# Dynamic-time-warping alignment, context expansion along the path, gated feed-forward layer

A Trainium2 kernel in raw Bass, and a series of changes to it. Each change is traced through the code, then its result is given.

The kernel normalises `x`, forms distances to the context with tensor-engine matmuls, and stages them in padded DRAM rows, from which `dring` is loaded with a skew. The vector engine runs the warping recurrence in a `Fori` of `STEPS` steps a trip, with 32 segments per batch on the partitions, while gpsimd turns `up_better` and `left_worse` into `choice` blocks, most of which the sync engine saves to `ch_scr`. A backward `Fori` over `tring` and `ering` walks the path from `choice` blocks, all but the last two of them reloaded, and the tensor and scalar engines sum it into `cnt`. The path then selects context rows, which are added to `x` before a gated feed-forward layer. All order between engines comes from hand-written semaphores such as `fwd_block`, `choice_ready` and `bwd_block`; `reg_a`, `reg_b` and `reg_c` are reused by successive phases.

## The inputs

The reference program's inputs, by name, type and shape:

~~~text
x: float32 [4, 1024, 512]
ctx_1024: float32 [4, 1024, 512]
L0_ffn_W_r: float32 [512, 512]
L0_ffn_W_k: float32 [512, 512]
L0_ffn_W_v: float32 [512, 512]
L0_ffn_mu_r: float32 [512]
L0_ffn_mu_k: float32 [512]
~~~

## The kernel

This version passes the check below.

~~~python
import concourse.bass as bass
from concourse import mybir
from contextlib import ExitStack
FP32 = mybir.dt.float32
BF16 = mybir.dt.bfloat16
ALU = mybir.AluOpType
ACT = mybir.ActivationFunctionType
B, N, C = 4, 1024, 512
P = 128
KC = C // P
SEG, W = P // B, N * B // P
SKEW = 2
PAD = SKEW * (SEG - 1)
TB = 68
STEPS = 2 * TB
NT = 1088
NBLK = NT // TB
PITCH = 1152
IB = 128
NIB = N // IB
JT = N // P
RR = 8
BIG = 1e30
DIAG, UP = 128.0, 129.0
MAGIC = 12582912.0
NTILE = B * N // P
GT = 4
NG = NTILE // GT
assert PAD <= NT - N and NT % STEPS == 0 and NT >= N + PAD and PITCH >= PAD + NT and STEPS % RR == 0 and TB % 2 == 0
def pair(buf, r, lo, hi):
    ring = buf.shape[1]
    r %= ring
    if r == ring - 1:
        return buf[:, ring - 1::-(ring - 1), lo:hi]
    return buf[:, r:r + 2, lo:hi]
def pair_down(buf, r):
    r %= buf.shape[1]
    return buf[:, r:r + 2, W - 1::-1]
def dtw_ffn_kernel(nc, x, ctx_in, w_r, w_k, w_v, mu_r, mu_k, out):
    with ExitStack() as es:
        def sb(name, shape, dt=FP32):
            return es.enter_context(nc.sbuf_tensor(name, shape, dt))
        def sem(name):
            return es.enter_context(nc.semaphore(name))
        d_scr = nc.dram_tensor("d_scratch", (B * N, PITCH), FP32, kind="Internal").ap()
        ch_scr = nc.dram_tensor("choice_scratch", (NBLK, P, TB * (W + 1)), BF16, kind="Internal").ap()
        cnt_scr = nc.dram_tensor("count_scratch", (2 * P, NT), FP32, kind="Internal").ap()
        reg_a = sb("reg_a", [P, KC * B * N])
        reg_b = sb("reg_b", [P, 12480])
        reg_c = sb("reg_c", [P, 18048])
        ident = sb("ident", [P, P])
        identb = sb("identb", [P, P], BF16)
        eps = sb("eps", [P, 1])
        tiny = sb("tiny", [P, 1])
        magic = sb("magic", [P, 2])
        mu = sb("mu", [P, 2, KC])
        omu = sb("omu", [P, 2, KC])
        iota1 = sb("iota1", [P, N])
        bsel = sb("bsel", [P, B])
        bsrow = sb("bsrow", [B, B, P])
        sqj = sb("sqj", [P, C])
        aa = sb("aa", [P, B])
        aaT = sb("aaT", [B, IB])
        bb = sb("bb", [P, NTILE])
        stat = sb("stat", [P, GT, 6])
        mv = sb("mv", [P, 2, GT, 2])
        sd = sb("sd", [P, 2, GT])
        rstd = sb("rstd", [P, 2, GT])
        rrow = sb("rrow", [P, RR, W + 2])
        mrow = sb("mrow", [P, RR, W + 1])
        padm = sb("padm", [P, TB], BF16)
        cmid = sb("cmid", [P, TB])
        path = sb("path", [P, 2, NIB, B])
        tpre = sb("tpre", [P, 2, N], BF16)
        def part(region, at, size, pattern=None, dt=FP32, **dims):
            a = region[:, at:at + size]
            if dt != FP32:
                a = a.bitcast(dt)
            return a.rearrange(pattern, **dims) if pattern else a
        xnT = part(reg_a, 0, KC * B * N, "p (k t) -> p k t", k=KC)
        wT = part(reg_a, 0, 3 * KC * C, "p (m k c) -> p m k c", m=3, k=KC)
        pm = part(reg_a, 6144, N * NIB, "p (a i j) -> p a i j", BF16, a=2, i=NIB)
        cun = part(reg_a, 14336, 2 * N, "p (q i) -> p q i", q=2)
        ctxn = part(reg_b, 0, B * C, "p (b c) -> p b c", b=B)
        ctxT = part(reg_b, 2048, KC * B * IB, "p (k t) -> p k t", k=KC)
        dstage = part(reg_b, 4096, 2 * JT * IB, "p (a g c) -> p a g c", a=2, g=JT)
        drelu = part(reg_b, 6144, JT * IB, "p (g c) -> p g c", g=JT)
        dring = part(reg_b, 7168, 2 * (W + 1) * TB, "p (a w t) -> p a w t", a=2, w=W + 1)
        tring = part(reg_b, 0, STEPS * (W + 1) // 2, "p (t w) -> p t w", BF16, t=STEPS)
        ering = part(reg_b, 2640, STEPS * (W + 2) // 2, "p (t w) -> p t w", BF16, t=STEPS)
        wnat = part(reg_b, 5360, KC * C, "p (a c) -> p a c", a=KC)
        cnt = part(reg_b, 10240, 2 * NT, "p (q t) -> p q t", q=2)
        ctxb = part(reg_b, 0, NIB * C, "p (i c) -> p i c", i=NIB)
        parts = part(reg_b, 4096, 3 * NIB * C // 2, "p (q i c) -> p q i c", BF16, q=3, i=NIB)
        xs = part(reg_c, 0, NTILE * C, "p (n c) -> p n c", n=NTILE)
        up_better = part(reg_c, 0, STEPS * W // 2, "p (t w) -> p t w", BF16, t=STEPS)
        left_worse = part(reg_c, 2176, STEPS * W // 2, "p (t w) -> p t w", BF16, t=STEPS)
        choice = part(reg_c, 4352, STEPS * (W + 1) // 2, "p (t w) -> p t w", BF16, t=STEPS)
        xg = part(reg_c, 0, 2 * GT * C, "p (a q c) -> p a q c", a=2, q=GT)
        xn2 = part(reg_c, 4096, GT * C, "p (q c) -> p q c", q=GT)
        xT = part(reg_c, 6144, KC * (C + 1), "p (k t) -> p k t", k=KC)
        shift = part(reg_c, 8200, 2 * C, "p (a t) -> p a t", a=2)
        xr = part(reg_c, 9224, KC * C, "p (k t) -> p k t", k=KC)
        xk = part(reg_c, 11272, KC * C, "p (k t) -> p k t", k=KC)
        kact = part(reg_c, 13320, KC * C, "p (k t) -> p k t", k=KC)
        sig = part(reg_c, 15368, 2 * C, "p (a t) -> p a t", a=2)
        rv = part(reg_c, 16392, 2 * C, "p (a t) -> p a t", a=2)
        krelu = part(reg_c, 17416, C)
        ps = [es.enter_context(nc.psum_tensor(f"ps{n}", [P, 512], FP32)) for n in range(8)]
        const_ready = sem("const_ready")
        pool_chain = sem("pool_chain")
        lanes_ready = sem("lanes_ready")
        x_loaded = [sem(f"x_loaded{g}") for g in range(NG)]
        choice_ready = sem("choice_ready")
        choice_written = [sem("choice_written0"), sem("choice_written1")]
        choice_loaded = [sem("choice_loaded0"), sem("choice_loaded1")]
        mu_loaded = sem("mu_loaded")
        w_loaded = sem("w_loaded")
        ctx_loaded = sem("ctx_loaded")
        pad_written = sem("pad_written")
        stats_ready = sem("stats_ready")
        sd_ready = sem("sd_ready")
        xn_ready = sem("xn_ready")
        xt_in_psum = sem("xt_in_psum")
        xt_ready = sem("xt_ready")
        bb_ready = sem("bb_ready")
        dve_step = sem("dve_step")
        ctxt_in_psum = sem("ctxt_in_psum")
        ctxt_ready = sem("ctxt_ready")
        aa_ready = sem("aa_ready")
        aat_in_psum = sem("aat_in_psum")
        aat_ready = sem("aat_ready")
        d_in_psum = sem("d_in_psum")
        d_relu_done = sem("d_relu_done")
        d_staged = sem("d_staged")
        d_written = [sem("d_written0"), sem("d_written1")]
        d_loaded = [sem("d_loaded0"), sem("d_loaded1")]
        fwd_block = sem("fwd_block")
        fwd_done = sem("fwd_done")
        bwd_block = sem("bwd_block")
        ring_free = sem("ring_free")
        w_in_psum = sem("w_in_psum")
        w_ready = sem("w_ready")
        cnt_in_psum = sem("cnt_in_psum")
        cnt_taken = sem("cnt_taken")
        cnt_rounded = sem("cnt_rounded")
        cnt_written = sem("cnt_written")
        cun_loaded = sem("cun_loaded")
        path_in_psum = sem("path_in_psum")
        path_ready = sem("path_ready")
        pm_ready = sem("pm_ready")
        ctxb_loaded = sem("ctxb_loaded")
        hi_ready = sem("hi_ready")
        rest_ready = sem("rest_ready")
        mid_ready = sem("mid_ready")
        lo_ready = sem("lo_ready")
        exp_in_psum = sem("exp_in_psum")
        xmid_ready = sem("xmid_ready")
        xg_loaded = [sem("xg_loaded0"), sem("xg_loaded1")]
        stats2_ready = sem("stats2_ready")
        sd2_ready = sem("sd2_ready")
        xn2_ready = sem("xn2_ready")
        t2_in_psum = sem("t2_in_psum")
        t2_ready = sem("t2_ready")
        border_ready = sem("border_ready")
        xk_ready = sem("xk_ready")
        xr_ready = sem("xr_ready")
        k_in_psum = sem("k_in_psum")
        k_relu_done = sem("k_relu_done")
        k_ready = sem("k_ready")
        r_in_psum = sem("r_in_psum")
        sig_ready = sem("sig_ready")
        v_in_psum = sem("v_in_psum")
        rv_ready = sem("rv_ready")
        y_ready = sem("y_ready")
        y_written = [sem("y_written0"), sem("y_written1")]
        x_h = x.rearrange("b (g q p) c -> (b g) p q c", q=GT, p=P)
        out_h = out.rearrange("b (g q p) c -> (b g) p q c", q=GT, p=P)
        ctx_h = ctx_in.rearrange("b (n p) c -> n p b c", p=P)
        ctxb_h = ctx_in.rearrange("b (n p) c -> b p n c", p=P)
        d_h = d_scr.rearrange("(b g p) c -> b p g c", b=B, p=P)
        block = es.enter_context(nc.Block())
        @block.sync
        def _(sp):
            with nc.allow_non_contiguous_dma("mu, one value in each row"):
                for m, h in enumerate((mu_r, mu_k)):
                    sp.dma_start(mu[:, m, :], h.rearrange("(k p) -> p k", p=P)).then_inc(mu_loaded, 16)
            sp.dma_start(ctxn, ctx_h[0]).then_inc(ctx_loaded, 16)
            for g in range(NG):
                sp.dma_start(xs[:, GT * g:GT * g + GT], x_h[g]).then_inc(x_loaded[g], 16)
            def load_ctx(n):
                sp.wait_ge(ctxt_in_psum, B * n)
                sp.wait_ge(aa_ready, B * n)
                sp.dma_start(ctxn, ctx_h[n]).then_inc(ctx_loaded, 16)
            load_ctx(1)
            at = 1
            sp.wait_ge(pad_written, 32)
            for k in range(NBLK):
                last = min(NIB - 1, (TB * k + TB - 1) // IB)
                while at < min(NIB - 1, last + 1):
                    at += 1
                    load_ctx(at)
                for a in range(2):
                    sp.wait_ge(d_written[a], 16 * (B // 2) * (last + 1))
                if k >= 2:
                    sp.wait_ge(fwd_block, k)
                for b in range(B):
                    src = bass.AP(d_scr.tensor, b * N * PITCH + PAD + TB * k,
                                  [[W * PITCH - SKEW, SEG], [PITCH, W], [1, TB]])
                    sp.dma_start(dring[SEG * b:SEG * b + SEG, k % 2, 0:W, :], src).then_inc(d_loaded[k % 2], 16)
                if k >= 2:
                    sp.wait_ge(choice_ready, k + 1)
                    sp.dma_start(ch_scr[k - 2], choice[:, TB * (k % 2):TB * (k % 2) + TB, :]
                                 .rearrange("p t w -> p (t w)")).then_inc(choice_written[k % 2], 16)
            sp.wait_ge(fwd_done, 1)
            for m, h in enumerate((w_r, w_k, w_v)):
                if m:
                    sp.wait_ge(w_in_psum, KC * m)
                sp.dma_start(wnat, h.rearrange("(a p) c -> p a c", p=P)).then_inc(w_loaded, 16)
            for a in range(2):
                sp.wait_ge(choice_written[a], 16 * (NBLK // 2 - 1))
            for k in range(2, NBLK):
                sp.wait_ge(bwd_block, k - 1)
                m = NBLK - 1 - k
                sp.dma_start(choice[:, TB * (m % 2):TB * (m % 2) + TB, :].rearrange("p t w -> p (t w)"),
                             ch_scr[m]).then_inc(choice_loaded[m % 2], 16)
            sp.wait_ge(cnt_rounded, 2 * NBLK)
            for q in range(2):
                sp.dma_start(cnt_scr[q * P:q * P + P, :], cnt[:, q, :]).then_inc(cnt_written, 16)
            sp.wait_ge(cnt_written, 32)
            for q in range(2):
                for b in range(B):
                    src = bass.AP(cnt_scr.tensor, (q * P + SEG * b) * NT, [[NT + SKEW, SEG], [1, N]])
                    sp.dma_start(cun[SEG * b:SEG * b + SEG, q, :], src).then_inc(cun_loaded, 16)
            sp.wait_ge(cnt_in_psum, 2 * NBLK)
            sp.wait_ge(w_in_psum, 3 * KC)
            sp.dma_start(ctxb, ctxb_h[0]).then_inc(ctxb_loaded, 16)
            for g in range(2):
                sp.dma_start(xg[:, g], x_h[g]).then_inc(xg_loaded[g], 16)
            for g in range(NG):
                b = g // 2
                if g % 2 == 0 and b + 1 < B:
                    sp.wait_ge(lo_ready, NIB * (b + 1))
                    sp.dma_start(ctxb, ctxb_h[b + 1]).then_inc(ctxb_loaded, 16)
                sp.wait_ge(y_ready, GT * (g + 1))
                sp.dma_start(out_h[g], xg[:, g % 2]).then_inc(y_written[g % 2], 16)
                if g + 2 < NG:
                    sp.wait_ge(y_written[g % 2], 16 * (g // 2 + 1))
                    sp.dma_start(xg[:, g % 2], x_h[g + 2]).then_inc(xg_loaded[g % 2], 16)
            for a in range(2):
                sp.wait_ge(y_written[a], 16 * NG // 2)
        @block.gpsimd
        def _(pool):
            steps = [0]
            def after(ins):
                steps[0] += 1
                ins.then_inc(pool_chain, 1)
                pool.wait_ge(pool_chain, steps[0])
            after(pool.memset(ident[:, :], 0.0))
            after(pool.affine_select(out=ident[:, :], in_=ident[:, :], compare_op=ALU.not_equal, fill=1.0,
                                     base=0, pattern=[[-1, P]], channel_multiplier=1))
            after(pool.tensor_copy(identb[:, :], ident[:, :]))
            after(pool.memset(bsrow[:, :, :], 0.0))
            after(pool.affine_select(out=bsrow[:, :, :], in_=bsrow[:, :, :], compare_op=ALU.not_equal, fill=1.0,
                                     base=0, pattern=[[-1, B], [0, P]], channel_multiplier=1))
            after(pool.memset(tiny[:, :], 1e-34))
            pool.memset(eps[:, :], 1e-5).then_inc(const_ready, 1)
            zeros = part(reg_b, 7168, W * (NT - N), "p (r c) -> p r c", r=W)
            after(pool.memset(zeros, 0.0))
            rows = d_scr.rearrange("(p r) c -> p r c", p=P)
            pool.dma_start(rows[:, :, 0:PAD], zeros[:, :, 0:PAD]).then_inc(pad_written, 16)
            pool.dma_start(rows[:, :, PAD + N:PAD + NT], zeros).then_inc(pad_written, 16)
            after(pool.memset(magic[:, 0:1], MAGIC))
            after(pool.memset(magic[:, 1:2], -MAGIC))
            after(pool.memset(bsel[:, :], 0.0))
            for b in range(B):
                after(pool.memset(bsel[SEG * b:SEG * b + SEG, b:b + 1], 1.0))
            after(pool.iota(iota1[:, :], pattern=[[1, N]], base=1, channel_multiplier=0,
                            allow_small_or_imprecise_dtypes=True))
            after(pool.memset(padm[:, :], UP))
            for b in range(B):
                q = padm[SEG * b:SEG * b + SEG, :]
                after(pool.affine_select(out=q, in_=q, compare_op=ALU.is_gt, fill=0.0, base=NT - TB - N + 1,
                                         pattern=[[1, TB]], channel_multiplier=-SKEW))
            pool.wait_ge(pad_written, 32)
            after(pool.memset(dring[:, :, W, :], 0.0))
            for b in range(B):
                q = dring[SEG * b:SEG * b + SEG, :, W, :]
                after(pool.affine_select(out=q, in_=q, compare_op=ALU.not_equal, fill=BIG, base=1 - SEG,
                                         pattern=[[0, 2], [0, TB]], channel_multiplier=1))
            pool.wait_ge(xt_in_psum, NTILE)
            pool.wait_ge(bb_ready, NTILE)
            pool.memset(choice[:, :, W:W + 1], 0.0).then_inc(lanes_ready, 1)
            pool.sem_inc(choice_ready, 2)
            for k in range(NBLK - 1):
                rows = slice(TB * (k % 2), TB * (k % 2) + TB)
                pool.wait_ge(fwd_block, k + 2)
                if k >= 2:
                    pool.wait_ge(choice_written[k % 2], 16 * (k // 2))
                after(pool.tensor_scalar(up_better[:, rows, :], up_better[:, rows, :], DIAG, None, ALU.add))
                pool.tensor_tensor(choice[:, rows, 0:W], up_better[:, rows, :], left_worse[:, rows, :],
                                   ALU.mult).then_inc(choice_ready, 1)
            for b in range(B):
                for i in range(NIB):
                    pool.wait_ge(hi_ready, NIB * b + i + 1)
                    pool.tensor_tensor(ctxb[:, i], ctxb[:, i], parts[:, 0, i], ALU.subtract).then_inc(rest_ready, 1)
                for i in range(NIB):
                    pool.wait_ge(mid_ready, NIB * b + i + 1)
                    pool.tensor_tensor(parts[:, 2, i], ctxb[:, i], parts[:, 1, i], ALU.subtract).then_inc(lo_ready, 1)
        @block.scalar
        def _(act):
            act.wait_ge(const_ready, 1)
            for g in range(NG + 1):
                if g < NG:
                    act.wait_ge(stats_ready, g + 1)
                    if g >= 2:
                        act.wait_ge(xn_ready, GT * (g - 1))
                    act.activation(sd[:, g % 2], mv[:, g % 2, :, 1], ACT.Sqrt, bias=eps[:, 0:1]).then_inc(sd_ready, 1)
                for n in range(GT * (g - 1), GT * g) if g else ():
                    act.wait_ge(xn_ready, n + 1)
                    if n:
                        act.wait_ge(bb_ready, n)
                    act.activation(sqj[:, :], xs[:, n], ACT.Square,
                                   accum_out=bb[:, n:n + 1]).then_inc(bb_ready, 1)
                    act.wait_ge(xt_in_psum, n + 1)
                    act.activation(xnT[:, :, P * n:P * n + P], ps[n % 2][:, :].rearrange("p (k t) -> p k t", k=KC),
                                   ACT.Copy).then_inc(xt_ready, 1)
            squares = 0
            act.wait_ge(bb_ready, NTILE)
            for n in range(NIB):
                act.wait_ge(ctx_loaded, 16 * (n + 1))
                if n:
                    act.wait_ge(aat_in_psum, n)
                for b in range(B):
                    if squares:
                        act.wait_ge(aa_ready, squares)
                    act.activation(sqj[:, :], ctxn[:, b], ACT.Square, accum_out=aa[:, b:b + 1]).then_inc(aa_ready, 1)
                    squares += 1
                if n:
                    act.wait_ge(d_in_psum, 2 * B * n)
                for b in range(B):
                    act.wait_ge(ctxt_in_psum, B * n + b + 1)
                    act.activation(ctxT[:, :, IB * b:IB * b + IB],
                                   ps[4 + b % 2][:, :].rearrange("p (k t) -> p k t", k=KC), ACT.Copy)\
                       .then_inc(ctxt_ready, 1)
                act.wait_ge(aat_in_psum, n + 1)
                act.activation(aaT[:, :], ps[6][0:B, 0:IB], ACT.Copy, scale=-0.5).then_inc(aat_ready, 1)
                for b in range(B):
                    o = B * n + b
                    if o:
                        act.wait_ge(d_staged, o)
                    for h in range(2):
                        act.wait_ge(d_in_psum, 2 * o + h + 1)
                        for q in range(4):
                            g = 4 * h + q
                            last = act.activation(drelu[:, g], ps[2 * (b % 2) + h][:, IB * q:IB * q + IB], ACT.Relu,
                                                  bias=bb[:, JT * b + g:JT * b + g + 1], scale=-2.0)
                        last.then_inc(d_relu_done, 1)
                    act.wait_ge(d_relu_done, 2 * (o + 1))
                    if o >= 2:
                        act.wait_ge(d_written[o % 2], 16 * (o // 2))
                    act.activation(dstage[:, o % 2], drelu, ACT.Sqrt, bias=tiny[:, 0:1]).then_inc(d_staged, 1)
                    act.wait_ge(d_staged, o + 1)
                    act.dma_start(d_h[b, :, :, PAD + IB * n:PAD + IB * n + IB], dstage[:, o % 2])\
                       .then_inc(d_written[o % 2], 16)
            for n in range(3 * KC):
                act.wait_ge(w_in_psum, n + 1)
                act.activation(wT[:, n // KC, :, P * (n % KC):P * (n % KC) + P],
                               ps[4 + n % 2][:, :].rearrange("p (k t) -> p k t", k=KC), ACT.Copy).then_inc(w_ready, 1)
            act.wait_ge(lanes_ready, 1)
            for k in range(NBLK):
                lo = NT - TB * (k + 1)
                act.wait_ge(cnt_in_psum, 2 * k + 1)
                act.activation(cnt[:, 0, lo:lo + TB], ps[2 * (k % 2)][:, 0:TB], ACT.Copy).then_inc(cnt_rounded, 1)
                act.wait_ge(cnt_in_psum, 2 * k + 2)
                if k:
                    act.wait_ge(cnt_rounded, 2 * k)
                act.activation(cmid[:, :], ps[2 * (k % 2) + 1][:, 0:TB], ACT.Identity, bias=magic[:, 0:1],
                               scale=1.0 / DIAG).then_inc(cnt_taken, 1)
                act.wait_ge(cnt_taken, k + 1)
                act.activation(cnt[:, 1, lo:lo + TB], cmid[:, :], ACT.Identity, bias=magic[:, 1:2])\
                   .then_inc(cnt_rounded, 1)
            def first_parts(b):
                act.wait_ge(ctxb_loaded, 16 * (b + 1))
                if b:
                    act.wait_ge(exp_in_psum, 2 * GT * b)
                for i in range(NIB):
                    act.activation(parts[:, 0, i], ctxb[:, i], ACT.Copy).then_inc(hi_ready, 1)
            def second_parts(b):
                for i in range(NIB):
                    act.wait_ge(rest_ready, NIB * b + i + 1)
                    act.activation(parts[:, 1, i], ctxb[:, i], ACT.Copy).then_inc(mid_ready, 1)
            def deviation(g):
                act.wait_ge(stats2_ready, g + 1)
                if g >= 2:
                    act.wait_ge(xn2_ready, GT * (g - 1))
                act.activation(sd[:, g % 2], mv[:, g % 2, :, 1], ACT.Sqrt, bias=eps[:, 0:1]).then_inc(sd2_ready, 1)
            act.wait_ge(cun_loaded, 128)
            first_parts(0)
            second_parts(0)
            deviation(0)
            for g in range(NG):
                act.wait_ge(border_ready, g + 1)
                for n in range(GT * g, GT * g + GT):
                    act.wait_ge(t2_in_psum, n + 1)
                    act.activation(xT[:, :, 1 + P * (n % GT):1 + P * (n % GT) + P],
                                   ps[2 + n % 2][:, :].rearrange("p (k t) -> p k t", k=KC), ACT.Copy)\
                       .then_inc(t2_ready, 1)
                if g + 1 < NG:
                    deviation(g + 1)
                more = g % 2 == 0 and g // 2 + 1 < B
                if more:
                    first_parts(g // 2 + 1)
                if g:
                    act.wait_ge(v_in_psum, GT * g)
                for n in range(KC * g, KC * g + KC):
                    act.wait_ge(k_in_psum, n + 1)
                    if n:
                        act.wait_ge(k_ready, n)
                    act.activation(krelu, ps[4 + n % 2][:, :], ACT.Relu).then_inc(k_relu_done, 1)
                    act.wait_ge(k_relu_done, n + 1)
                    act.activation(kact[:, n % KC], krelu, ACT.Square).then_inc(k_ready, 1)
                if more:
                    second_parts(g // 2 + 1)
                for n in range(GT * g, GT * g + GT):
                    act.wait_ge(r_in_psum, n + 1)
                    if n >= 2:
                        act.wait_ge(rv_ready, n - 1)
                    act.activation(sig[:, n % 2], ps[6][:, :], ACT.Sigmoid).then_inc(sig_ready, 1)
        @block.tensor
        def _(pe):
            pe.wait_ge(const_ready, 1)
            for n in range(NTILE):
                pe.wait_ge(xn_ready, n + 1)
                if n >= 2:
                    pe.wait_ge(xt_ready, n - 1)
                for k in range(KC):
                    last = pe.transpose(ps[n % 2][:, P * k:P * k + P], xs[:, n, P * k:P * k + P],
                                        ident[:, :])
                last.then_inc(xt_in_psum, 1)
            pe.wait_ge(xt_ready, NTILE)
            for n in range(NIB):
                pe.wait_ge(ctx_loaded, 16 * (n + 1))
                for b in range(B):
                    if B * n + b >= 2:
                        pe.wait_ge(ctxt_ready, B * n + b - 1)
                    for k in range(KC):
                        last = pe.transpose(ps[4 + b % 2][:, P * k:P * k + P], ctxn[:, b, P * k:P * k + P],
                                            ident[:, :])
                    last.then_inc(ctxt_in_psum, 1)
                pe.wait_ge(aa_ready, B * (n + 1))
                if n:
                    pe.wait_ge(aat_ready, n)
                pe.transpose(ps[6][0:B, 0:IB], aa[:, :], ident[:, :]).then_inc(aat_in_psum, 1)
                pe.wait_ge(ctxt_ready, B * (n + 1))
                pe.wait_ge(aat_ready, n + 1)
                for b in range(B):
                    for h in range(2):
                        o = 2 * (B * n + b) + h
                        if o >= 4:
                            pe.wait_ge(d_relu_done, o - 3)
                        for q in range(4):
                            dst = ps[2 * (b % 2) + h][:, IB * q:IB * q + IB]
                            j = N * b + P * (4 * h + q)
                            for k in range(KC):
                                pe.matmul(dst, xnT[:, k, j:j + P], ctxT[:, k, IB * b:IB * b + IB],
                                          start=(k == 0), stop=False)
                            last = pe.matmul(dst, bsrow[:, b, :], aaT[:, :], start=False, stop=True)
                        last.then_inc(d_in_psum, 1)
            for n in range(3 * KC):
                pe.wait_ge(w_loaded, 16 * (n // KC + 1))
                if n >= 2:
                    pe.wait_ge(w_ready, n - 1)
                for k in range(KC):
                    last = pe.transpose(ps[4 + n % 2][:, P * k:P * k + P], wnat[:, n % KC, P * k:P * k + P],
                                        ident[:, :])
                last.then_inc(w_in_psum, 1)
            pe.wait_ge(d_relu_done, 2 * B * NIB)
            pe.sem_inc(ring_free, 1)
            for k in range(NBLK):
                pe.wait_ge(bwd_block, k + 1)
                if k >= 2:
                    pe.wait_ge(cnt_rounded, 2 * (k - 1))
                at = TB * (k % 2)
                for q, (ring, first) in enumerate(((tring, 0), (ering, 1))):
                    for j in range(W):
                        rows = ring[:, at + TB - 1:at - 1 if at else None:-1, first + j]
                        last = pe.matmul(ps[2 * (k % 2) + q][:, 0:TB], identb[:, :], rows,
                                         start=(j == 0), stop=(j == W - 1))
                    last.then_inc(cnt_in_psum, 1)
                pe.wait_ge(cnt_in_psum, 2 * (k + 1))
                pe.sem_inc(ring_free, 1)
            pe.wait_ge(lanes_ready, 1)
            pe.wait_ge(w_ready, 3 * KC)
            pe.wait_ge(cun_loaded, 128)
            for q in range(2):
                for i in range(NIB):
                    last = pe.matmul(ps[4][:, (NIB * q + i) * B:(NIB * q + i + 1) * B],
                                     cun[:, q, P * i:P * i + P], bsel[:, :], start=True, stop=True)
            last.then_inc(path_in_psum, 1)
            def expand(g):
                b = g // 2
                pe.wait_ge(pm_ready, NIB * (b + 1))
                pe.wait_ge(lo_ready, NIB * (b + 1))
                for n in range(GT * g, GT * g + GT):
                    if n >= 2:
                        pe.wait_ge(xmid_ready, n - 1)
                    j = P * (n % JT)
                    for q in range(3):
                        for i in range(NIB):
                            last = pe.matmul(ps[n % 2][:, :], pm[:, b % 2, i, j:j + P], parts[:, q, i],
                                             start=(q == i == 0), stop=(q == 2 and i == NIB - 1))
                    last.then_inc(exp_in_psum, 1)
            pe.wait_ge(path_ready, 1)
            expand(0)
            for g in range(NG):
                for n in range(GT * g, GT * g + GT):
                    pe.wait_ge(xn2_ready, n + 1)
                    if n >= 2:
                        pe.wait_ge(t2_ready, n - 1)
                    for k in range(KC):
                        last = pe.transpose(ps[2 + n % 2][:, P * k:P * k + P], xn2[:, n % GT, P * k:P * k + P],
                                            ident[:, :])
                    last.then_inc(t2_in_psum, 1)
                if g + 1 < NG:
                    expand(g + 1)
                pe.wait_ge(xk_ready, g + 1)
                for n in range(KC * g, KC * g + KC):
                    if n >= 2:
                        pe.wait_ge(k_relu_done, n - 1)
                    m = P * (n % KC)
                    for c in range(KC):
                        last = pe.matmul(ps[4 + n % 2][:, :], wT[:, 1, c, m:m + P], xk[:, c],
                                         start=(c == 0), stop=(c == KC - 1))
                    last.then_inc(k_in_psum, 1)
                pe.wait_ge(xr_ready, g + 1)
                for n in range(GT * g, GT * g + GT):
                    t = P * (n % GT)
                    if n:
                        pe.wait_ge(sig_ready, n)
                    for c in range(KC):
                        last = pe.matmul(ps[6][:, :], xr[:, c, t:t + P], wT[:, 0, c, :],
                                         start=(c == 0), stop=(c == KC - 1))
                    last.then_inc(r_in_psum, 1)
                    pe.wait_ge(k_ready, KC * (g + 1))
                    if n:
                        pe.wait_ge(rv_ready, n)
                    for c in range(KC):
                        last = pe.matmul(ps[7][:, :], kact[:, c, t:t + P], wT[:, 2, c, :],
                                         start=(c == 0), stop=(c == KC - 1))
                    last.then_inc(v_in_psum, 1)
        @block.vector
        def _(dve):
            steps = [0]
            def after(ins):
                steps[0] += 1
                ins.then_inc(dve_step, 1)
                dve.wait_ge(dve_step, steps[0])
            def stats(src, g, ready):
                for q in range(GT):
                    last = dve.bn_stats(stat[:, q], src[:, q])
                after(last)
                for q in range(GT):
                    last = dve.bn_aggr(mv[:, g % 2, q], stat[:, q])
                steps[0] += 1
                last.then_inc(dve_step, 1)
                dve.wait_ge(dve_step, steps[0])
                dve.sem_inc(ready, 1)
            def normalise(dst, src, g, sd_sem, ready):
                dve.wait_ge(sd_sem, g + 1)
                after(dve.reciprocal(rstd[:, g % 2], sd[:, g % 2]))
                for q in range(GT):
                    dve.tensor_scalar(dst[:, q], src[:, q], mv[:, g % 2, q, 0:1], rstd[:, g % 2, q:q + 1],
                                      ALU.subtract, ALU.mult).then_inc(ready, 1)
            dve.wait_ge(const_ready, 1)
            dve.wait_ge(mu_loaded, 32)
            after(dve.tensor_scalar(omu[:, :, :], mu[:, :, :], -1.0, 1.0, ALU.mult, ALU.add))
            for g in range(NG + 1):
                if g < NG:
                    dve.wait_ge(x_loaded[g], 16)
                    stats(xs[:, GT * g:GT * g + GT], g, stats_ready)
                if g:
                    tiles = xs[:, GT * (g - 1):GT * g]
                    normalise(tiles, tiles, g - 1, sd_ready, xn_ready)
            after(dve.memset(rrow[:, :, :], BIG))
            after(dve.memset(mrow[:, :, :], BIG))
            for b in range(B):
                after(dve.memset(rrow[SEG * b:SEG * b + 1, RR - 1, 0:1], 0.0))
            dve.wait_ge(lanes_ready, 1)
            dve.sem_clear(dve_step)
            with dve.Fori(0, NT // STEPS) as it:
                for t in range(STEPS):
                    r = t % RR
                    if t % TB == 0:
                        dve.wait_ge(d_loaded[t // TB], it * (16 * B) + 16 * B)
                    if t:
                        dve.wait_ge(dve_step, 4 * t - 1)
                    if t % TB == 2:
                        dve.wait_ge(choice_ready, it * 2 + t // TB + 1)
                    if t % TB == 3:
                        dve.sem_inc(fwd_block, 1)
                    dve.tensor_tensor(mrow[:, r, 0:W], rrow[:, (r - 1) % RR, 1:W + 1], rrow[:, (r - 1) % RR, 0:W],
                                      ALU.min).then_inc(dve_step, 1)
                    dve.stream_shuffle(rrow[:, (r + 1) % RR, 0:1], rrow[:, (r - 1) % RR, W + 1:W + 2],
                                       [SEG - 1] + list(range(SEG - 1))).then_inc(dve_step, 1)
                    dve.wait_ge(dve_step, 4 * t + 1)
                    dve.tensor_tensor_scan(rrow[:, r, 1:W + 2], mrow[:, r, :], dring[:, t // TB, :, t % TB],
                                           rrow[:, r, 0:1], ALU.min, ALU.add).then_inc(dve_step, 1)
                    if t % 2 == 0:
                        dve.tensor_tensor(pair_down(up_better, t - 2), pair(rrow, r - 3, 1, W + 1),
                                          pair(rrow, r - 3, 0, W), ALU.is_lt).then_inc(dve_step, 1)
                    else:
                        dve.tensor_tensor(pair_down(left_worse, t - 3), pair(mrow, r - 3, 0, W),
                                          pair(rrow, r - 3, 0, W), ALU.is_le).then_inc(dve_step, 1)
                dve.wait_ge(dve_step, 4 * STEPS)
                dve.sem_clear(dve_step)
            dve.wait_ge(choice_written[1], 16 * (NBLK // 2 - 1))
            dve.scalar_tensor_tensor(choice[:, TB:STEPS, 0:W], up_better[:, TB:STEPS, :], DIAG,
                                     left_worse[:, TB:STEPS, :], ALU.add, ALU.mult).then_inc(dve_step, 1)
            for a in range(2):
                dve.wait_ge(d_written[a], 16 * B * NIB // 2)
            dve.memset(tring[:, 0:1, 0:W], 1.0).then_inc(dve_step, 1)
            dve.memset(tring[:, :, W:W + 1], 1.0).then_inc(dve_step, 1)
            dve.memset(ering[:, 0:SKEW, :], 0.0).then_inc(dve_step, 1)
            dve.memset(ering[:, STEPS - 1:STEPS, :], 0.0).then_inc(dve_step, 1)
            dve.wait_ge(dve_step, 5)
            dve.tensor_tensor(choice[:, TB:STEPS, 0:W], choice[:, TB:STEPS, 0:W],
                              padm[:, :].unsqueeze(2).broadcast_to([P, TB, W]), ALU.max).then_inc(dve_step, 1)
            for b in range(B):
                dve.memset(tring[SEG * b:SEG * b + 1, :, W:W + 1], 0.0).then_inc(dve_step, 1)
            dve.wait_ge(dve_step, 6 + B)
            dve.wait_ge(choice_ready, NBLK + 1)
            for a in range(2):
                dve.sem_inc(choice_loaded[a], 16)
            dve.sem_inc(fwd_done, 1)
            dve.sem_clear(dve_step)
            with dve.Fori(0, NT // STEPS) as it:
                for u in range(STEPS):
                    if u:
                        dve.wait_ge(dve_step, 3 * u)
                    if u % TB == 0:
                        dve.wait_ge(choice_loaded[(u // TB + 1) % 2], it * 16 + 16)
                        if u:
                            dve.sem_inc(bwd_block, 1)
                    if u % TB == TB - 3:
                        dve.wait_ge(ring_free, it * 2 + (u // TB + 1))
                    dve.tensor_tensor_scan(ering[:, u, 1:W + 2], choice[:, STEPS - 1 - u, :], tring[:, u, :],
                                           ering[:, u, 0:1], ALU.max, ALU.mult).then_inc(dve_step, 1)
                    dve.stream_shuffle(ering[:, (u + 1) % STEPS, 0:1], ering[:, (u - 1) % STEPS, W + 1:W + 2],
                                       list(range(1, SEG)) + [0]).then_inc(dve_step, 1)
                    dve.wait_ge(dve_step, 3 * u + 1)
                    dve.scalar_tensor_tensor(tring[:, (u + 1) % STEPS, 0:W], ering[:, u, 1:W + 1], DIAG,
                                             ering[:, u, 0:W], ALU.is_gt, ALU.logical_or).then_inc(dve_step, 1)
                dve.wait_ge(dve_step, 3 * STEPS)
                dve.sem_inc(bwd_block, 1)
                dve.sem_clear(dve_step)
            steps[0] = 0
            dve.wait_ge(path_in_psum, 1)
            after(dve.tensor_copy(path[:, :, :, :].rearrange("p q i b -> p (q i b)"), ps[4][:, 0:2 * NIB * B]))
            dve.sem_inc(path_ready, 1)
            def build(b):
                if b >= 2:
                    dve.wait_ge(exp_in_psum, 2 * GT * (b - 1))
                for i in range(NIB):
                    if NIB * b + i >= 2:
                        dve.wait_ge(pm_ready, NIB * b + i - 1)
                    after(dve.tensor_scalar(tpre[:, i % 2], iota1[:, :], path[:, 1, i, b:b + 1], None, ALU.is_ge))
                    dve.scalar_tensor_tensor(pm[:, b % 2, i], iota1[:, :], path[:, 0, i, b:b + 1], tpre[:, i % 2],
                                             ALU.is_le, ALU.mult).then_inc(pm_ready, 1)
            def mid(g):
                dve.wait_ge(xg_loaded[g % 2], 16 * (g // 2 + 1))
                for n in range(GT * g, GT * g + GT):
                    dve.wait_ge(exp_in_psum, n + 1)
                    dve.tensor_tensor(xg[:, g % 2, n % GT], xg[:, g % 2, n % GT], ps[n % 2][:, :], ALU.add)\
                       .then_inc(xmid_ready, 1)
                dve.wait_ge(xmid_ready, GT * (g + 1))
                stats(xg[:, g % 2], g, stats2_ready)
                if g:
                    dve.wait_ge(t2_in_psum, GT * g)
                normalise(xn2, xg[:, g % 2], g, sd2_ready, xn2_ready)
            def border(g):
                if g % 2 == 0:
                    after(dve.memset(xT[:, :, 0:1], 0.0))
                else:
                    after(dve.tensor_copy(xT[:, :, 0:1], xT[:, :, C:C + 1]))
                dve.sem_inc(border_ready, 1)
            build(0)
            mid(0)
            border(0)
            for g in range(NG):
                dve.wait_ge(t2_ready, GT * (g + 1))
                for m, dst, used, ready in ((1, xk, k_in_psum, xk_ready), (0, xr, r_in_psum, xr_ready)):
                    if g:
                        dve.wait_ge(used, GT * g)
                    for c in range(KC):
                        after(dve.tensor_scalar(shift[:, c % 2], xT[:, c, 0:C], omu[:, m, c:c + 1], None, ALU.mult))
                        after(dve.scalar_tensor_tensor(dst[:, c], xT[:, c, 1:C + 1], mu[:, m, c:c + 1], shift[:, c % 2],
                                                       ALU.mult, ALU.add))
                    dve.sem_inc(ready, 1)
                if g + 1 < NG:
                    border(g + 1)
                    mid(g + 1)
                if g % 2 == 0 and g // 2 + 1 < B:
                    build(g // 2 + 1)
                for n in range(GT * g, GT * g + GT):
                    dve.wait_ge(sig_ready, n + 1)
                    dve.wait_ge(v_in_psum, n + 1)
                    dve.tensor_tensor(rv[:, n % 2], ps[7][:, :], sig[:, n % 2], ALU.mult).then_inc(rv_ready, 1)
                    dve.wait_ge(rv_ready, n + 1)
                    dve.tensor_tensor(xg[:, g % 2, n % GT], xg[:, g % 2, n % GT], rv[:, n % 2], ALU.add)\
                       .then_inc(y_ready, 1)
_INS = ["x", "ctx_1024", "L0_ffn_W_r", "L0_ffn_W_k", "L0_ffn_W_v", "L0_ffn_mu_r", "L0_ffn_mu_k"]
def kernel(**inputs):
    import numpy as _np
    import concourse.bacc as _bacc
    from concourse import mybir as _mybir
    from concourse.bass_utils import run_bass_kernel_spmd as _run
    nc = _bacc.Bacc("TRN2", target_bir_lowering=False, num_devices=1)
    arrays, args = {}, []
    for name in _INS:
        a = _np.ascontiguousarray(inputs[name])
        arrays[f"in_{name}"] = a
        args.append(nc.dram_tensor(f"in_{name}", a.shape, _mybir.dt.from_np(a.dtype), kind="ExternalInput").ap())
    out = nc.dram_tensor("out_y", (4, 1024, 512), _mybir.dt.float32, kind="ExternalOutput").ap()
    dtw_ffn_kernel(nc, *args, out)
    return _run(nc, [arrays], core_ids=[0]).results[0]["out_y"]
~~~

## The check

Each version is built for the chip and then run in the instruction-level simulator with its race detector on. The run must end, and the outputs must be finite and agree with the reference within bounds. A version can fail by a data race (a PSUM bank conflict among them), a semaphore race, a deadlock, NaN or inf, wrong values, a read of memory that it has not written, or a refusal by the build. The simulator fills memory that was never written with NaN and refuses most reads of bytes that still belong to an earlier tile.

## Change 1, to the kernel above

~~~diff
--- before.py
+++ after.py
@@ -619,7 +619,7 @@
                                      left_worse[:, TB:STEPS, :], ALU.add, ALU.mult).then_inc(dve_step, 1)
             for a in range(2):
                 dve.wait_ge(d_written[a], 16 * B * NIB // 2)
-            dve.memset(tring[:, 0:1, 0:W], 1.0).then_inc(dve_step, 1)
+            dve.memset(tring[:, 0:1, :], 1.0).then_inc(dve_step, 1)
             dve.memset(tring[:, :, W:W + 1], 1.0).then_inc(dve_step, 1)
             dve.memset(ering[:, 0:SKEW, :], 0.0).then_inc(dve_step, 1)
             dve.memset(ering[:, STEPS - 1:STEPS, :], 0.0).then_inc(dve_step, 1)
~~~

The change widens the memset of row 0 of `tring` from lanes `0:W` to all `W + 1` lanes. Two things are to be checked: whether the write of lane `W` in row 0 is ordered against the next memset, of `tring[:, :, W:W + 1]`, and whether the zeros at partitions `SEG * b` are written after both memsets.

`tring` has `W + 1` = 33 lanes a row, so the widened memset writes lanes 0 to 32 of row 0. The line after it, `dve.memset(tring[:, :, W:W + 1], 1.0)`, writes lane 32 of all 136 rows, row 0 included. Both run on the vector engine and each increments `dve_step`, but no `wait_ge` stands between them. The Trainium skill's VectorE page says that the drain between two Vector instructions is a start-to-start gap and no data-visibility fence. Lane 32 of row 0 in `reg_b` is therefore written twice with no order between the writes, which is a data race.

The zeros come later. `dve_step` was cleared at the end of the forward loop; `scalar_tensor_tensor` and four memsets raise it to 5, and `dve.wait_ge(dve_step, 5)` precedes the loop that zeroes partitions `SEG * b`. That place holds.

Both memsets store 1.0, so a chip would hold the same byte values in either order. Only the check's ordering rule is broken, and it is broken at the second memset.

Verdict: it fails with a data race.

Result: the version failed with a data race.

~~~text
RaceCondition: Single-core race (core 0)
WRITE(reg_b) without proper synchronization with prior op WRITE(reg_b) which is DVE instruction #4465, but this WRITE is only synchronized with DVE instructions through #4463.
Prior Instruction I-7499 : DVE Memset wait:S[d_written1]>=256 out=[dt.bfloat16@reg_b_set:[[24960, 128], [1, 33]]] mode=Const constant=16256  update:S[dve_step]++1
Current Instruction I-7500 : DVE Memset out=[dt.bfloat16@reg_b_set+32:[[24960, 128], [33, 136]]] mode=Const constant=16256  update:S[dve_step]++1
~~~

## Change 2, to the kernel above

~~~diff
--- before.py
+++ after.py
@@ -9,24 +9,24 @@
 P = 128
 KC = C // P
 SEG, W = P // B, N * B // P
-SKEW = 2
+SKEW = 3
 PAD = SKEW * (SEG - 1)
-TB = 68
+TB = 80
 STEPS = 2 * TB
-NT = 1088
+NT = 1120
 NBLK = NT // TB
-PITCH = 1152
+PITCH = 1216
 IB = 128
 NIB = N // IB
 JT = N // P
-RR = 8
+RR = 16
 BIG = 1e30
 DIAG, UP = 128.0, 129.0
 MAGIC = 12582912.0
 NTILE = B * N // P
 GT = 4
 NG = NTILE // GT
-assert PAD <= NT - N and NT % STEPS == 0 and NT >= N + PAD and PITCH >= PAD + NT and STEPS % RR == 0 and TB % 2 == 0
+assert NT % STEPS == 0 and NT >= N + PAD and PITCH >= PAD + NT and STEPS % RR == 0 and TB % 2 == 0
 def pair(buf, r, lo, hi):
     ring = buf.shape[1]
     r %= ring
~~~

The change sets `SKEW` to 3, enlarges `TB`, `NT`, `PITCH` and `RR`, and drops `PAD <= NT - N` from the assert. Two things are to be checked: whether each `stream_shuffle` delivers the neighbouring segment's edge value with a delay of `SKEW` steps, and whether `up_better`, `left_worse` and `choice` occupy disjoint parts of `reg_c` at the new `STEPS`.

The step `[W * PITCH - SKEW, SEG]` gives segment s column t − 3s at step t. The forward shuffle copies row `(r - 1) % RR` into row `(r + 1) % RR`, a fixed delay of two steps. Segment s at step t − 1 holds column t − 1 − 3s, while segment s + 1 at step t + 1 needs column t − 2 − 3s. The edge is one column off, so values would be wrong; outputs are compared only once the run ends.

In `reg_c`, `up_better` now takes 160 · 32 / 2 = 2560 words from 0, but `left_worse` still starts at 2176, which is row 136 of `up_better`. At t = 138 of the first trip, `pair_down(up_better, t - 2)` writes rows 136 and 137, which are rows 0 and 1 of `left_worse`.

Gpsimd's block 0 multiply reads `left_worse` rows 0 to 79, released by `fwd_block` reaching 2 at t = 83. In this trip the vector engine waits for `choice_ready` at 1 and 2 only, both met by `pool.sem_inc(choice_ready, 2)`. Nothing holds the write at t = 138 behind that read: a data race during the run, met first.

Verdict: it fails with a data race.

Result: the version failed with a data race.

~~~text
RaceCondition: Single-core race (core 0)
WRITE(reg_c) without proper synchronization with prior op READ(reg_c) which is Pool instruction #36, but this WRITE is only synchronized with Pool instructions through #34.
Prior Instruction I-365 :  PL TensorTensor wait:S[pool_chain]>=26 out=[dt.bfloat16@reg_c_set+8704:[[36096, 128], [33, 80], [1, 32]]] in=[dt.bfloat16@reg_c_set:[[36096, 128], [1, 2560]], dt.bfloat16@reg_c_set+4352:[[36096, 128], [1, 2560]]] op=AluOpType.mult  update:S[choice_ready]++1
Current Instruction I-7326 : DVE TensorTensor out=[dt.bfloat16@reg_c_set+4383:[[36096, 128], [32, 2], [-1, 32]]] in=[dt.float32@rrow_set+239:[[544, 128], [34, 2], [1, 32]], dt.float32@rrow_set+238:[[544, 128], [34, 2], [1, 32]]] op=AluOpType.is_lt  update:S[dve_step]++1
~~~

## Change 3, to the kernel above

~~~diff
--- before.py
+++ after.py
@@ -112,7 +112,7 @@
         lanes_ready = sem("lanes_ready")
         x_loaded = [sem(f"x_loaded{g}") for g in range(NG)]
         choice_ready = sem("choice_ready")
-        choice_written = [sem("choice_written0"), sem("choice_written1")]
+        choice_written = sem("choice_written")
         choice_loaded = [sem("choice_loaded0"), sem("choice_loaded1")]
         mu_loaded = sem("mu_loaded")
         w_loaded = sem("w_loaded")
@@ -211,15 +211,14 @@
                 if k >= 2:
                     sp.wait_ge(choice_ready, k + 1)
                     sp.dma_start(ch_scr[k - 2], choice[:, TB * (k % 2):TB * (k % 2) + TB, :]
-                                 .rearrange("p t w -> p (t w)")).then_inc(choice_written[k % 2], 16)
+                                 .rearrange("p t w -> p (t w)")).then_inc(choice_written, 16)
             sp.wait_ge(fwd_done, 1)
             for m, h in enumerate((w_r, w_k, w_v)):
                 if m:
                     sp.wait_ge(w_in_psum, KC * m)
                 sp.dma_start(wnat, h.rearrange("(a p) c -> p a c", p=P)).then_inc(w_loaded, 16)
-            for a in range(2):
-                sp.wait_ge(choice_written[a], 16 * (NBLK // 2 - 1))
             for k in range(2, NBLK):
+                sp.wait_ge(choice_written, 16 * (NBLK - 2))
                 sp.wait_ge(bwd_block, k - 1)
                 m = NBLK - 1 - k
                 sp.dma_start(choice[:, TB * (m % 2):TB * (m % 2) + TB, :].rearrange("p t w -> p (t w)"),
@@ -296,7 +295,7 @@
                 rows = slice(TB * (k % 2), TB * (k % 2) + TB)
                 pool.wait_ge(fwd_block, k + 2)
                 if k >= 2:
-                    pool.wait_ge(choice_written[k % 2], 16 * (k // 2))
+                    pool.wait_ge(choice_written, 16 * (k - 1))
                 after(pool.tensor_scalar(up_better[:, rows, :], up_better[:, rows, :], DIAG, None, ALU.add))
                 pool.tensor_tensor(choice[:, rows, 0:W], up_better[:, rows, :], left_worse[:, rows, :],
                                    ALU.mult).then_inc(choice_ready, 1)
@@ -614,7 +613,7 @@
                                           pair(rrow, r - 3, 0, W), ALU.is_le).then_inc(dve_step, 1)
                 dve.wait_ge(dve_step, 4 * STEPS)
                 dve.sem_clear(dve_step)
-            dve.wait_ge(choice_written[1], 16 * (NBLK // 2 - 1))
+            dve.wait_ge(choice_written, 16 * (NBLK - 2))
             dve.scalar_tensor_tensor(choice[:, TB:STEPS, 0:W], up_better[:, TB:STEPS, :], DIAG,
                                      left_worse[:, TB:STEPS, :], ALU.add, ALU.mult).then_inc(dve_step, 1)
             for a in range(2):
~~~

The change merges the two `choice_written` semaphores into one, rewrites the waits as running totals, and moves sync's wait into its reload loop. Two things are to be checked: whether gpsimd's wait for `16 * (k - 1)` passes only after the write to `ch_scr[k - 2]` has finished, and whether `16 * (NBLK - 2)` covers every write before `choice` is overwritten or reloaded.

Sync issues the write to `ch_scr[k - 2]` in pass k and the four `dring` loads of block k + 1 afterwards, on the same queue. Outer sizes 128 and 32 spread each DMA over all 16 engines. The Trainium skill's DMA page says that each engine's semaphore increment lands only after that engine's earlier writes. In block k + 1 the vector engine waits for `it * (16 * B) + 16 * B` on `d_loaded`. That is every load of this parity issued so far, since the next needs a `fwd_block` posted in block k + 2. At step 3 it then posts `fwd_block` = k + 2.

Gpsimd waits for exactly that before `16 * (k - 1)`. By then writes 0 to k − 2 have landed with all their increments, so early increments from write k − 1 cannot stand in for them.

The loop for k = 2 to 15 issues 14 writes, and 16 · 14 = 224 = `16 * (NBLK - 2)` is the whole sum. The vector engine waits for it before writing `choice[:, TB:STEPS, 0:W]`, sync before every reload. The last write needs `choice_ready` at 16, supplied by gpsimd's blocks 0 to 13, so no circle forms.

Verdict: it passes the check.

Result: the version passed the check.

## Change 4, on top of change 3

~~~diff
--- before.py
+++ after.py
@@ -618,7 +618,7 @@
                                      left_worse[:, TB:STEPS, :], ALU.add, ALU.mult).then_inc(dve_step, 1)
             for a in range(2):
                 dve.wait_ge(d_written[a], 16 * B * NIB // 2)
-            dve.memset(tring[:, 0:1, 0:W], 1.0).then_inc(dve_step, 1)
+            dve.memset(tring[:, 0:1, :], 1.0).then_inc(dve_step, 1)
             dve.memset(tring[:, :, W:W + 1], 1.0).then_inc(dve_step, 1)
             dve.memset(ering[:, 0:SKEW, :], 0.0).then_inc(dve_step, 1)
             dve.memset(ering[:, STEPS - 1:STEPS, :], 0.0).then_inc(dve_step, 1)
~~~

With `choice_written` already a single semaphore, the change extends the memset of `tring[:, 0:1, 0:W]` to the whole row. Two things are to be checked: whether the memsets of `tring[:, 0:1, :]` and `tring[:, :, W:W + 1]` are ordered where they share bytes, and whether the wait for `dve_step` at 5 still covers both before lane `W` is zeroed.

With W = 32, `tring[:, 0:1, :]` names lanes 0 to 32 of row 0, and `tring[:, :, W:W + 1]` names lane 32 of rows 0 to 135. They share lane 32 of row 0 on every partition. In the version it starts from, the first memset stopped at lane 31 and the two were disjoint. The waits above them, on `choice_written` and `d_written`, concern DMAs and are passed before the first memset is issued. Between the memsets there is only `.then_inc(dve_step, 1)`, which signals a completion that nobody waits for there.

The Trainium skill's VectorE page denies that the drain between back-to-back Vector instructions is a data-visibility fence. The second write to that lane of `reg_b` is thus unordered with the first: a data race.

The wait at 5 does cover both. One `scalar_tensor_tensor` and four memsets make five increments from the cleared `dve_step`, and the zeroing of lane `W` follows that wait. It stands too late to part the memsets from each other. As each stores 1.0, a chip would end with the same contents; the fault is against the check's rule.

Verdict: it fails with a data race.

Result: the version failed with a data race.

~~~text
RaceCondition: Single-core race (core 0)
WRITE(reg_b) without proper synchronization with prior op WRITE(reg_b) which is DVE instruction #4465, but this WRITE is only synchronized with DVE instructions through #4463.
Prior Instruction I-7511 : DVE Memset wait:S[d_written1]>=256 out=[dt.bfloat16@reg_b_set:[[24960, 128], [1, 33]]] mode=Const constant=16256  update:S[dve_step]++1
Current Instruction I-7512 : DVE Memset out=[dt.bfloat16@reg_b_set+32:[[24960, 128], [33, 136]]] mode=Const constant=16256  update:S[dve_step]++1
~~~

## Change 5, to the kernel above

~~~diff
--- before.py
+++ after.py
@@ -367,7 +367,6 @@
                 act.wait_ge(w_in_psum, n + 1)
                 act.activation(wT[:, n // KC, :, P * (n % KC):P * (n % KC) + P],
                                ps[4 + n % 2][:, :].rearrange("p (k t) -> p k t", k=KC), ACT.Copy).then_inc(w_ready, 1)
-            act.wait_ge(lanes_ready, 1)
             for k in range(NBLK):
                 lo = NT - TB * (k + 1)
                 act.wait_ge(cnt_in_psum, 2 * k + 1)
@@ -490,7 +489,6 @@
                     last.then_inc(cnt_in_psum, 1)
                 pe.wait_ge(cnt_in_psum, 2 * (k + 1))
                 pe.sem_inc(ring_free, 1)
-            pe.wait_ge(lanes_ready, 1)
             pe.wait_ge(w_ready, 3 * KC)
             pe.wait_ge(cun_loaded, 128)
             for q in range(2):
~~~

The change removes the `lanes_ready` waits that the scalar and tensor engines make around the backward pass, leaving the vector engine's. Two things are to be checked: whether the remaining waits order gpsimd's writes of `magic` and `dring` before the scalar engine reads `magic` and writes `cnt`, and whether they order its writes of `bsel` before the tensor engine's matmuls into `ps[4]`.

Gpsimd's writes of `magic` and of `dring` lane `W` all go through `after`, which waits on `pool_chain` for each completion. The memset of `choice[:, :, W:W + 1]` is issued after them and raises `lanes_ready`. The vector engine keeps `dve.wait_ge(lanes_ready, 1)` before its forward loop, and every `dve.sem_inc(bwd_block, 1)` lies beyond it in the backward loop. The tensor engine waits for `bwd_block` at k + 1 before the matmuls that raise `cnt_in_psum`. The scalar engine waits for `cnt_in_psum` at `2 * k + 1` before writing `cnt[:, 0]`, and at `2 * k + 2` before its first read of `magic`. So both uses follow gpsimd's writes, including where `cnt` from word 10240 overlaps `dring`, which ends at 11656.

`bsel` is written through `after` too, ahead of `lanes_ready`. Before the matmuls into `ps[4]`, the tensor engine has passed `bwd_block` waits for 1 to 16 in its own program, two posts in each of eight trips. Each lies behind the vector engine's wait, so `bsel` is complete. The bank itself is free through `pe.wait_ge(w_ready, 3 * KC)`, all 12 weight copies, and `cun_loaded` at 128 still guards `cun`.

Verdict: it passes the check.

Result: the version passed the check.
